# A change to a kernel

A Trainium2 kernel in raw Bass. Each change is traced through the code before it is run; then its result is given, and at the end why.

## The inputs

From the reference program:

~~~python
kernel_name = 'mk_dlrm_tower_d1_rec_r8_ae8b43'
~~~

The reference program's inputs, by name, type and shape:

~~~text
dense_ctx: float32 [512, 16]
ids: int32 [512, 39]
tbl_0: float32 [12500, 16]
tbl_1: float32 [12500, 16]
tbl_2: float32 [1000, 16]
tbl_3: float32 [1250, 16]
tbl_4: float32 [1250, 16]
tbl_5: float32 [1000, 16]
tbl_6: float32 [1250, 16]
tbl_7: float32 [125000, 16]
tbl_8: float32 [125000, 16]
tbl_9: float32 [1000, 16]
tbl_10: float32 [125000, 16]
tbl_11: float32 [125000, 16]
tbl_12: float32 [1250, 16]
tbl_13: float32 [125000, 16]
tbl_14: float32 [1250, 16]
tbl_15: float32 [1000, 16]
tbl_16: float32 [1250, 16]
tbl_17: float32 [12500, 16]
tbl_18: float32 [1000, 16]
tbl_19: float32 [12500, 16]
tbl_20: float32 [125000, 16]
tbl_21: float32 [1250, 16]
tbl_22: float32 [1250, 16]
tbl_23: float32 [12500, 16]
tbl_24: float32 [1000, 16]
tbl_25: float32 [1000, 16]
tbl_26: float32 [12500, 16]
tbl_27: float32 [1250, 16]
tbl_28: float32 [12500, 16]
tbl_29: float32 [125000, 16]
tbl_30: float32 [125000, 16]
tbl_31: float32 [12500, 16]
tbl_32: float32 [125000, 16]
tbl_33: float32 [125000, 16]
tbl_34: float32 [1250, 16]
tbl_35: float32 [12500, 16]
tbl_36: float32 [12500, 16]
tbl_37: float32 [1250, 16]
tbl_38: float32 [1000, 16]
W_top1: float32 [400, 512]
b_top1: float32 [512]
W_top2: float32 [512, 256]
b_top2: float32 [256]
W_top3: float32 [256, 1]
L0_rec_W0: float32 [128, 1521]
L0_rec_b0: float32 [128]
L0_rec_W1: float32 [128, 4992]
L0_rec_b1: float32 [128]
L0_rec_W2: float32 [128, 4992]
L0_rec_b2: float32 [128]
~~~

## The kernel

This version passes the check below. Parts that the changes do not touch are left out, as marked.

~~~python
from contextlib import ExitStack
import numpy as np
import concourse.bass as bass
from concourse import mybir
F32 = mybir.dt.float32
F32R = mybir.dt.float32r
I32 = mybir.dt.int32
ALU = mybir.AluOpType
ACT = mybir.ActivationFunctionType
AX_X = mybir.AxisListType.X
VOCABS = [12500, 12500, 1000, 1250, 1250, 1000, 1250, 125000, 125000, 1000, 125000, 125000, 1250,
          125000, 1250, 1000, 1250, 12500, 1000, 12500, 125000, 1250, 1250, 12500, 1000, 1000, 12500,
          1250, 12500, 125000, 125000, 12500, 125000, 125000, 1250, 12500, 12500, 1250, 1000]
B, FIELDS, D, H = 512, 39, 16, 128
CTX = 16
N1, N2 = 512, 256
COLS = B * D
CW = 512
CHUNKS = COLS // CW
CB = CW // D
HALF_CHUNKS = CHUNKS // 2
# ... lines 22 to 29 stand in the diff
QT = -(-SHIFTS // SPT)
QT_LAST = (SPT - 1) * FIELDS
X_ROWS = FIELDS + SPT * QT - 1
DUP = X_ROWS - FIELDS
# ... lines 34 to 57 stand in the diff
    return range(g * GF, min(FIELDS, (g + 1) * GF))
D_FIELDS = [j for g in D_GROUPS for j in fields_of(g)]
D_ENDS = [sum(len(fields_of(g)) for g in D_GROUPS[:d + 1]) for d in range(ND)]
# ... lines 61 to 67 stand in the diff
    with ExitStack() as stack:
        def sb(name, shape, dt=F32):
            return stack.enter_context(nc.sbuf_tensor(name, shape, dt))
        def ps(name):
            return stack.enter_context(nc.psum_tensor(name, [128, 512], F32))
        def sem(name):
            return stack.enter_context(nc.semaphore(name))
# ... lines 75 to 79 left out
        w0_sb = sb("w0_sb", [PK, QT, H])
# ... lines 81 to 83 left out
        bias_sb = sb("bias_sb", [128, 3])
        bias0d = sb("bias0d", [128, 1])
        bias2d = sb("bias2d", [128, 1])
        b1_rows = sb("b1_rows", [128, H])
        no_bias = sb("no_bias", [128, H])
        bt1_sb = sb("bt1_sb", [128, N1 // 128])
        bt2_sb = sb("bt2_sb", [128, N2 // 128])
        wt3_sb = sb("wt3_sb", [128, N2 // 128])
# ... lines 92 to 108 stand in the diff
        z = sb("z", [128, 3, B])
        w1_sb = g_sb[:, :, 0:H]
        w0b_sb = g_sb[0:PK, 0:QT, H:2 * H]
        h1 = products[:, 0:N1 // 128, :]
        h2 = products[:, N1 // 128:N1 // 128 + N2 // 128, :]
        y_sb = products[0:1, N1 // 128 + N2 // 128, :]
# ... lines 115 to 122 stand in the diff
        rows_picked = sem("rows_picked")
        gathered = [[sem(f"gathered_{half}{buf}") for buf in range(BUFS)] for half in ("first", "second")]
        written = [sem("written_first"), sem("written_second")]
        w0_loaded, late_loaded, small_loaded = sem("w0_loaded"), sem("late_loaded"), sem("small_loaded")
        w1_loaded = [sem(f"w1_loaded{part}") for part in range(3)]
# ... lines 128 to 134 stand in the diff
        transposed, xt_ready = sem("transposed"), sem("xt_ready")
        diag_copied = [sem("diag_copied_first"), sem("diag_copied_second")]
# ... lines 137 to 143 stand in the diff
        mlp_ready, mlp_stored = sem("mlp_ready"), sem("mlp_stored")
        mlp_loaded = sem("mlp_loaded")
        out_written = sem("out_written")
        block = stack.enter_context(nc.Block())
        def gathers_until(m):
            return 16 * HALF_G * (1 if isinstance(m, int) and m < BUFS else m - (BUFS - 2))
        @block.gpsimd
        def _(pool):
            def pick_rows(m, buf):
                ids_now = ids_sb[:, bass.ds(m, 1), :].rearrange("p a g -> p (a g)")
                nc.gpsimd.tensor_tensor(rows_now[:, buf, :], ids_now, bases_sb[:, :], ALU.add
                                        ).then_inc(rows_picked, 1)
                pool.wait_ge(rows_picked, m + 1)
                nc.gpsimd.tensor_tensor(passed[:, :], bases_sb[:, 0:1], bases_sb[:, 0:1], ALU.add)
            def gather(buf, g):
                parts = 128 if g < GATHERS - 1 else LAST_G
                nc.gpsimd.indirect_dma_start(
# ... lines 161 to 178 stand in the diff
                                pool.wait_ge(written[half], 32 * (n + 3))
                                if half == 0:
                                    pool.wait_ge(gathered[1][BUFS - 1], gathers_until(n + 2))
                                    pick_rows(n + 3, BUFS - 1)
                                else:
                                    nc.gpsimd.tensor_tensor(passed[:, :], bases_sb[:, 0:1], bases_sb[:, 0:1],
                                                            ALU.add)
                            gather(BUFS - 1, step)
# ... lines 187 to 197 left out
        def _(sp):
            def value(count):
                return count if isinstance(count, int) else sp.snap(sp.to_reg(count))
            def write_x(m, half, buf):
                there = value(gathers_until(m))
                sp.wait_ge(gathered[half][buf], there)
                def write(row, g0, g1, parts):
                    dst = bass.AP(x_rows.tensor, m * XC + row * CW, [[D, parts], [FPG * CW, g1 - g0], [1, D]])
                    sp.dma_start(dst, emb[0:parts, buf, g0:g1, :]).then_inc(written[half], 16)
                if half == 0:
                    write(0, 0, HALF_G, 128)
                    write(FIELDS, 0, HALF_G, 128)
# ... lines 210 to 241 stand in the diff
            sp.dma_start(ident[:, :], ident_in).then_inc(small_loaded, 16)
            sp.dma_start(mask[:, :], mask_in).then_inc(small_loaded, 16)
# ... lines 244 to 288 stand in the diff
            sp.wait_ge(mlp_stored, N1 // 128 + N2 // 128 + 1)
            sp.dma_start(out, y_sb[:, :]).then_inc(out_written, 16)
# ... lines 291 to 369 stand in the diff
            nc.vector.memset(diag[:, :, :, :], 0.0).then_inc(diag_zeroed, 1)
            dve.wait_ge(small_loaded, 64)
            nc.vector.tensor_scalar(bias0d[:, :], bias_sb[:, 0:1], float(D), None, ALU.mult)
            nc.vector.tensor_scalar(bias2d[:, :], bias_sb[:, 2:3], float(D), None, ALU.mult
                                    ).then_inc(bias_ready, 1)
            for part in range(3):
                j0, j1 = FIELDS * part // 3, FIELDS * (part + 1) // 3
                dve.wait_ge(w1_hi_ready, part + 1)
# ... lines 378 to 419 stand in the diff
                    bank, filled = d_ps[d % D_RING], d_filled
                    if d >= D_RING:
                        pe.wait_ge(vector_added, NDF * q + D_ENDS[d - D_RING])
                    elif not is_zero(q):
# ... lines 424 to 446 stand in the diff
                base = 0 if c0 < HALF_CHUNKS else HB
                pe.wait_ge(g_stored, BLKS * c1)
                if part == 0:
                    pe.wait_ge(late_loaded, 16 * (3 + HALF_CHUNKS))
                else:
                    pe.wait_ge(z3_stored, part)
                for j in range(FIELDS):
                    mm = nc.tensor.matmul(z3_ps[:, 0:(c1 - c0) * CB], w2_sb[:, j, :],
# ... lines 455 to 478 stand in the diff
            pe.wait_ge(w0_ready, 1)
            for t in range(QT):
# ... lines 481 to 495 stand in the diff
            pe.wait_ge(staged_ready, NA * (last_q + 1))
            def mlp1(mt, rows):
                cols = slice(128 * mt, 128 * (mt + 1))
                return nc.tensor.matmul(banks[mt][:, :], wt1_sb[:, rows, cols], z[:, rows, :],
                                        start=False, stop=(rows == 2))
            for mt in range(N1 // 128):
# ... lines 502 to 509 stand in the diff
                mlp1(mt, 1)
            pe.wait_ge(z3_stored, 3)
            for mt in range(N1 // 128):
                mlp1(mt, 2).then_inc(mlp_ready, 1)
            for mt in range(N2 // 128):
# ... lines 515 to 521 stand in the diff
                pe.wait_ge(mlp_stored, N1 // 128 + kt + 1)
                mm = nc.tensor.matmul(g_ps[0:1, :], wt3_sb[:, kt:kt + 1], h2[:, kt, :],
                                      start=(kt == 0), stop=(kt == N2 // 128 - 1))
# ... lines 525 to 573 stand in the diff
            def store_z3(part):
                cols = slice(PARTS[part][0] * CB, PARTS[part][1] * CB)
# ... lines 576 to 601 stand in the diff
                j0, j1 = FIELDS * part // 3, FIELDS * (part + 1) // 3
                nc.scalar.dma_start(w1_sb[:, j0:j1, :], w1[:, j0:j1, :]).then_inc(w1_loaded[part], 16)
            act.wait_ge(small_loaded, 64)
            act.wait_ge(diag_zeroed, 1)
            for i in range(BLKS):
                last = nc.scalar.copy(diag[:, i, :, FIELDS], mask[:, :])
            last.then_inc(diag_set, 1)
            for part in range(3):
                j0, j1 = FIELDS * part // 3, FIELDS * (part + 1) // 3
                act.wait_ge(w1_loaded[part], 16)
                nc.scalar.copy(w1_hi[:, j0:j1, :], w1_sb[:, j0:j1, :]).then_inc(w1_hi_ready, 1)
            store_xt(0, 0)
# ... lines 614 to 637 stand in the diff
def kernel(**inputs):
    import concourse.bacc as bacc
    from concourse.bass_utils import run_bass_kernel_spmd
# ... lines 641 to 644 left out
    first = np.zeros(GATHERS * FPG, np.int32)
# ... lines 646 to 672 left out
    aps = {n.removesuffix("_dram"): nc.dram_tensor(n, v.shape, mybir.dt.from_np(v.dtype), kind="ExternalInput").ap()
           for n, v in arrays.items()}
    aps["x_rows"] = nc.dram_tensor("x_rows", (CHUNKS, XC), F32, kind="Internal").ap()
    aps["out"] = nc.dram_tensor("out_dram", (1, B), F32, kind="ExternalOutput").ap()
# ... lines 677 to 679 left out
~~~

## The check

Each version is built for the chip and then run in the instruction-level simulator with its race detector on. The run must end, and the outputs must be finite and agree with the reference within bounds. A version can fail by a data race, a semaphore race, a deadlock, NaN or inf, wrong values, a read of memory that it has not written, or a refusal by the build. The simulator fills memory that was never written with NaN and refuses most reads of bytes that still belong to an earlier tile.

## Change 1, to the kernel above

~~~diff
--- before.py
+++ after.py
@@ -22,8 +22,6 @@
 HB = B // 2
 BLK_B = 128 // D
 BLKS = CW // 128
-PAIRS = BLKS // 2
-PW = 2 * 128
 SHIFTS = FIELDS // 2 + 1
 SPT = 128 // FIELDS
 PK = SPT * FIELDS
@@ -34,24 +32,34 @@
 XC = X_ROWS * CW
 GF = 512 // H
 GROUPS = -(-FIELDS // GF)
-D_GROUPS = (1, 4, 7, 9)
-A_GROUPS = (0, 2, 3, 5, 6, 8)
+D_GROUPS = (1, 4, 6, 9)
+A_GROUPS = (0, 2, 3, 5, 7, 8)
 ND, NA = len(D_GROUPS), len(A_GROUPS)
-D_RING, A_RING = 2, 3
-ADDS = NA - 2
+D_RING, A_RING = 2, 4
+ADDS = 4
+KEEP = NA - ADDS
+PARTS_LEFT = 2 + KEEP * GF
 PARTS = [(0, HALF_CHUNKS), (HALF_CHUNKS, CHUNKS - 4), (CHUNKS - 4, CHUNKS)]
+PART_AT = {HALF_CHUNKS: 0, CHUNKS - 1: 1}
 FPG = 128 // CB
 GATHERS = -(-FIELDS // FPG)
 HALF_G = GATHERS // 2
 LAST_G = CB * (FIELDS - FPG * (GATHERS - 1))
 BUFS = 3
-L0_AT = {(1, 1): 0, (1, 4): 1, (1, 7): 2, (2, 1): 3, (2, 5): 4, (2, 8): 5, (3, 1): 6}
-TRANSPOSE_AT = (2, 3)
-G_AT = {2: 0, 6: 1}
-PRODUCTS_AT = {(1, 1): [0], (1, 2): [1], (1, 3): [2], (2, 1): [3], (2, 3): [4], (3, 0): [5], (3, 3): [6]}
-FIRST_PRODUCTS_AT = {(0, 2): [0], (0, 3): [1], (1, 0): [2], (1, 1): [3], (1, 2): [4], (1, 3): [5], (2, 1): [6]}
-SECOND_PRODUCTS_AT = {(3, 1): [0, 1], (3, 2): [2, 3], (3, 3): [4, 5, 6]}
-GATHER_AT = {(0, 2): 0, (0, 4): 1, (1, 2): 2, (1, 4): 3, (1, 3): 4, (2, 2): 5, (2, 4): 6, (3, 2): 7, (3, 3): 8, (3, 4): 9}
+L0_AT = {(1, 0): 0, (1, 3): 1, (1, 6): 2, (1, 9): 3, (2, 2): 4, (2, 5): 5, (2, 8): 6}
+LATE_L0_AT = {(1, 8): 0, (2, 0): 1, (2, 2): 2, (2, 5): 3, (2, 8): 4, (3, 0): 5, (3, 2): 6}
+TRANSPOSE_AT, FIRST_TRANSPOSE_AT = (0, 5), (1, 5)
+STORE_XT_AT, FIRST_STORE_XT_AT = (0, 4), (1, 4)
+LAYER2_AT, STORE_Z3_AT = (1, 2), (1, 1)
+G_AT, STORE_G_AT = 7, 5
+REDUCE_AT = 1
+HIGH_X1_AT, LOW_X1_AT, SUM_X1_AT = (3, 3), (3, 2), (0, 0)
+NEXT_PRODUCTS_AT = {(2, 2): 0, (2, 3): 1, (3, 0): 2, (3, 3): 3}
+PRODUCTS_AT = {(0, 2): 4, (0, 3): 5, (1, 0): 6}
+FIRST_PRODUCTS_AT = {(1, 0): 0, (1, 2): 1, (1, 3): 2, (2, 0): 3, (2, 2): 4, (2, 3): 5, (3, 0): 6}
+SECOND_PRODUCTS_AT = {(0, 0): 0, (0, 2): 1, (0, 3): 2, (1, 0): 3, (1, 2): 4, (1, 3): 5, (2, 0): 6}
+FIRST_TILES = 4
+GATHER_AT = {(0, 1): 0, (0, 3): 1, (1, 1): 2, (1, 2): 3, (1, 3): 4, (2, 1): 5, (2, 3): 6, (3, 1): 7, (3, 2): 8, (3, 3): 9}
 W2_STEP = FIELDS // HALF_CHUNKS + 1
 W2_FIRST = FIELDS - W2_STEP * (HALF_CHUNKS - 1)
 def fields_of(g):
@@ -61,7 +69,7 @@
 NDF = len(D_FIELDS)
 def is_zero(count):
     return isinstance(count, int) and count == 0
-assert ND % D_RING == 0 and NA % A_RING == 0 and sorted(D_GROUPS + A_GROUPS) == list(range(GROUPS))
+assert ND % D_RING == 0 and NA * BLKS % A_RING == 0 and sorted(D_GROUPS + A_GROUPS) == list(range(GROUPS))
 assert all(len(fields_of(g)) == GF for g in A_GROUPS) and DUP == FPG * HALF_G and W2_FIRST > 0
 def build(nc, ids, bases, tables, x_rows, w0a, w0b, w1, w2, biases, b1_row, ctx_in, wt1, wt1c, bt1, wt2, bt2, wt3,
           ident_in, mask_in, out):
@@ -92,17 +100,13 @@
         ident = sb("ident", [128, 128])
         mask = sb("mask", [128, BLK_B])
         shifted = sb("shifted", [128, QT, CW])
-        rows3 = sb("rows3", [PK, CW])
+        rows3 = sb("rows3", [PK, 2, CW])
         products = sb("products", [128, QT, CW])
-        x1_hi = sb("x1_hi", [128, CW], F32R)
-        x1_lo = sb("x1_lo", [128, CW], F32R)
+        x1_hi = sb("x1_hi", [128, 2, CW], F32R)
+        x1_lo = sb("x1_lo", [128, 2, CW], F32R)
         xrow = sb("xrow", [FIELDS, CW])
-        xt = sb("xt", [128, BLKS, FIELDS])
-        staged = sb("staged", [128, ADDS, GF, H])
-        staged_last = sb("staged_last", [128, PAIRS, 2, GF, H])
-        sums = sb("sums", [128, PAIRS, 2, GF, H])
-        acc = sb("acc", [128, PAIRS, 2, 2, H])
-        fold = sb("fold", [128, 2, 2, H])
+        xt = sb("xt", [128, 2, BLKS, FIELDS])
+        parts = sb("parts", [128, 2, 2 + NA * GF, H])
         x2t = sb("x2t", [128, 2, H])
         diag = sb("diag", [128, BLKS, BLK_B, FIELDS + 1])
         g_sb = sb("g_sb", [128, FIELDS, HB])
@@ -115,8 +119,8 @@
         wt1_sb = shifted[:, 0:3, :]
         wt2_sb = shifted[:, 3:5, :].rearrange("p a (t n) -> p (a t) n", n=N2)
         wt1c_sb, ctx_sb = shifted[0:CTX, 5, :], shifted[0:CTX, 6, :]
-        quad_ps, misc_ps, g_ps = ps("quad_ps"), ps("misc_ps"), ps("g_ps")
-        xt_ps, z3_ps = misc_ps[:, 0:BLKS * FIELDS], misc_ps[:, 256:512]
+        quad_ps, g_ps = ps("quad_ps"), ps("g_ps")
+        xt_ps, z3_ps = quad_ps[:, 0:BLKS * FIELDS], quad_ps[:, 256:512]
         d_ps = [ps(f"d_ps{r}") for r in range(D_RING)]
         a_ps = [ps(f"a_ps{r}") for r in range(A_RING)]
         ids_loaded = sem("ids_loaded")
@@ -128,7 +132,8 @@
         w0_ready, bias_ready = sem("w0_ready"), sem("bias_ready")
         w1_hi_ready, w1_lo_ready = sem("w1_hi_ready"), sem("w1_lo_ready")
         diag_zeroed, diag_set = sem("diag_zeroed"), sem("diag_set")
-        x_loaded, xrow_loaded = sem("x_loaded"), sem("xrow_loaded")
+        x_loaded = [sem("x_loaded_first"), sem("x_loaded_second")]
+        xrow_loaded = sem("xrow_loaded")
         products_ready, products_used = sem("products_ready"), sem("products_used")
         x1_hi_ready, x1_lo_ready = sem("x1_hi_ready"), sem("x1_lo_ready")
         z1_summed, z1_biased = sem("z1_summed"), sem("z1_biased")
@@ -137,7 +142,6 @@
         d_filled, a_filled = sem("d_filled"), sem("a_filled")
         vector_added, pool_added = sem("vector_added"), sem("pool_added")
         staged_ready = sem("staged_ready")
-        last_added, folded, acc_added = sem("last_added"), sem("folded"), sem("acc_added")
         x2t_ready = sem("x2t_ready")
         g_ready, g_stored = sem("g_ready"), sem("g_stored")
         z3_ready, z3_stored = sem("z3_ready"), sem("z3_stored")
@@ -161,18 +165,19 @@
                     out=emb[0:parts, buf, g, :], out_offset=None, in_=tables[:, :],
                     in_offset=bass.IndirectOffsetOnAxis(ap=rows_now[0:parts, buf, g:g + 1], axis=0),
                 ).then_inc(gathered[g // HALF_G][buf], 16)
-            def add(n, i, a):
+            def add(n, i, k):
                 q = BLKS * n + i
-                pool.wait_ge(staged_ready, NA * q + a + 1)
-                if a > 1:
-                    pool.wait_ge(pool_added, ADDS * q + a - 1)
-                now = sums[:, i // 2, i % 2, :, :]
-                nc.gpsimd.tensor_tensor(now, now, staged[:, a - 1, :, :], ALU.add).then_inc(pool_added, 1)
+                pool.wait_ge(staged_ready, NA * q + KEEP + k + 1)
+                if k >= KEEP:
+                    pool.wait_ge(pool_added, ADDS * q + k - KEEP + 1)
+                now, more = 2 + GF * (k % KEEP), 2 + GF * (KEEP + k)
+                nc.gpsimd.tensor_tensor(parts[:, i % 2, now:now + GF, :], parts[:, i % 2, now:now + GF, :],
+                                        parts[:, i % 2, more:more + GF, :], ALU.add).then_inc(pool_added, 1)
             def body(n, gathering=True):
                 for i in range(BLKS):
-                    for a in range(1, ADDS + 1):
-                        add(n, i, a)
-                        step = GATHER_AT.get((i, a))
+                    for k in range(ADDS):
+                        add(n, i, k)
+                        step = GATHER_AT.get((i, k))
                         if gathering and step is not None:
                             if step in (0, HALF_G):
                                 half = step // HALF_G
@@ -210,32 +215,42 @@
                 else:
                     write(FPG * HALF_G, HALF_G, GATHERS - 1, 128)
                     write(FPG * (GATHERS - 1), GATHERS - 1, GATHERS, LAST_G)
-            def load_x(m):
-                all_written, multiplied = value(32 * (m + 1)), value(QT * m)
+            def load_x(m, u):
+                all_written = value(32 * (m + 1))
+                first_multiplied, multiplied = value(QT * m - QT + FIRST_TILES), value(QT * m)
                 sp.wait_ge(written[0], all_written)
                 sp.wait_ge(written[1], all_written)
                 if not is_zero(m):
-                    sp.wait_ge(products_ready, multiplied)
-                for s in reversed(range(SPT)):
-                    rows = slice(FIELDS * s, FIELDS * (s + 1))
-                    src = bass.AP(x_rows.tensor, m * XC + s * QT * CW, [[CW, FIELDS], [CW, QT], [1, CW]])
-                    sp.dma_start(shifted[rows, :, :], src).then_inc(x_loaded, 16)
-                    src = bass.AP(x_rows.tensor, m * XC, [[CW, FIELDS], [1, CW]])
-                    sp.dma_start(rows3[rows, :], src).then_inc(x_loaded, 16)
+                    sp.wait_ge(products_ready, first_multiplied)
+                halves = ((0, FIRST_TILES), (FIRST_TILES, QT))
+                for half, (t0, t1) in enumerate(halves):
+                    if half == 1 and not is_zero(m):
+                        sp.wait_ge(products_ready, multiplied)
+                    for s in reversed(range(SPT)):
+                        rows = slice(FIELDS * s, FIELDS * (s + 1))
+                        src = bass.AP(x_rows.tensor, m * XC + (s * QT + t0) * CW, [[CW, FIELDS], [CW, t1 - t0], [1, CW]])
+                        sp.dma_start(shifted[rows, t0:t1, :], src).then_inc(x_loaded[half], 16)
+                        if half == 0:
+                            src = bass.AP(x_rows.tensor, m * XC, [[CW, FIELDS], [1, CW]])
+                            sp.dma_start(rows3[rows, u, :], src).then_inc(x_loaded[half], 16)
             def load_xrow(m):
+                all_written, before = value(32 * (m + 1)), value(m)
+                sp.wait_ge(written[0], all_written)
+                sp.wait_ge(written[1], all_written)
                 if not is_zero(m):
-                    sp.wait_ge(transposed, m)
-                src = bass.AP(x_rows.tensor, m * XC, [[CW, FIELDS], [1, CW]])
-                sp.dma_start(xrow[:, :], src).then_inc(xrow_loaded, 16)
-            def copy_diag(P, pair):
-                transposed_now, taken_before = value(P + 1), value(2 * (P - 1))
+                    sp.wait_ge(transposed, before)
+                for r0, r1 in ((DUP, FIELDS), (0, DUP)):
+                    src = bass.AP(x_rows.tensor, m * XC + r0 * CW, [[CW, r1 - r0], [1, CW]])
+                    sp.dma_start(xrow[r0:r1, :], src).then_inc(xrow_loaded, 16)
+            def copy_diag(n, u, pair):
+                transposed_now, taken_before = value(n + 1), value(BLKS * (n - 1) + 2 * pair + 2)
                 sp.wait_ge(xt_ready, transposed_now)
-                if not (isinstance(P, int) and P < 2):
+                if not is_zero(n):
                     sp.wait_ge(g_ready, taken_before)
                 blks = slice(2 * pair, 2 * pair + 2)
                 for b in range(BLK_B):
                     rows = slice(D * b, D * (b + 1))
-                    sp.dma_start(diag[rows, blks, b, 0:FIELDS], xt[rows, blks, :]).then_inc(diag_copied[pair], 16)
+                    sp.dma_start(diag[rows, blks, b, 0:FIELDS], xt[rows, u, blks, :]).then_inc(diag_copied[pair], 16)
             sp.dma_start(ids_sb[:, :, :], ids).then_inc(ids_loaded, 16)
             sp.dma_start(bases_sb[:, :], bases).then_inc(ids_loaded, 16)
             sp.dma_start(bias_sb[:, :], biases).then_inc(small_loaded, 16)
@@ -244,45 +259,46 @@
             sp.dma_start(b1_rows[:, :], b1_row.to_broadcast([128, H])).then_inc(small_loaded, 16)
             write_x(0, 0, 0)
             write_x(0, 1, 0)
-            load_x(0)
             load_xrow(0)
+            load_x(0, 0)
             write_x(1, 0, 1)
             write_x(1, 1, 1)
-            load_x(1)
+            load_xrow(1)
+            load_x(1, 1)
             sp.wait_ge(diag_set, 1)
-            copy_diag(0, 0)
+            copy_diag(0, 0, 0)
             write_x(2, 0, 2)
-            def body(n, loading=True, writing=True, last=False):
+            def body(n, u, loading=True, writing=True, last=False):
                 if loading:
                     write_x(n + 2, 1, 2)
-                    load_x(n + 2)
-                copy_diag(PAIRS * n + 1, 1)
+                    load_xrow(n + 2)
+                    load_x(n + 2, u)
+                copy_diag(n, u, 1)
                 if last:
                     return
-                load_xrow(n + 1)
                 if writing:
                     write_x(n + 3, 0, 2)
-                copy_diag(PAIRS * (n + 1), 0)
-            copy_diag(1, 1)
-            load_xrow(1)
-            write_x(2, 1, 2)
-            load_x(2)
-            write_x(3, 0, 2)
-            copy_diag(PAIRS, 0)
+                copy_diag(n + 1, 1 - u, 0)
+            body(0, 0)
             late = ((bt1_sb[:, :], bt1), (bt2_sb[:, :], bt2), (wt3_sb[:, :], wt3))
             for dst, src in late:
                 sp.dma_start(dst, src).then_inc(late_loaded, 16)
             def load_w2(j, count):
                 sp.dma_start(w2_sb[:, bass.ds(j, count), :], w2[:, bass.ds(j, count), :]).then_inc(late_loaded, 16)
             load_w2(0, W2_FIRST)
-            with sp.Fori(1, HALF_CHUNKS) as n:
-                body(n)
-                load_w2(n * W2_STEP - (W2_STEP - W2_FIRST), W2_STEP)
-            with sp.Fori(HALF_CHUNKS, CHUNKS - 3) as n:
-                body(n)
-            body(CHUNKS - 3, writing=False)
-            body(CHUNKS - 2, loading=False, writing=False)
-            body(CHUNKS - 1, loading=False, writing=False, last=True)
+            body(1, 1)
+            load_w2(W2_FIRST, W2_STEP)
+            with sp.Fori(1, HALF_CHUNKS // 2) as h:
+                for u in range(2):
+                    body(2 * h + u, u)
+                    load_w2((2 * h + u) * W2_STEP - (W2_STEP - W2_FIRST), W2_STEP)
+            with sp.Fori(HALF_CHUNKS // 2, CHUNKS // 2 - 2) as h:
+                for u in range(2):
+                    body(2 * h + u, u)
+            body(CHUNKS - 4, 0)
+            body(CHUNKS - 3, 1, writing=False)
+            body(CHUNKS - 2, 0, loading=False, writing=False)
+            body(CHUNKS - 1, 1, loading=False, writing=False, last=True)
             sp.wait_ge(products_ready, QT * CHUNKS)
             for dst, src in ((wt1_sb, wt1), (wt1c_sb, wt1c), (wt2_sb, wt2), (ctx_sb, ctx_in)):
                 sp.dma_start(dst, src).then_inc(mlp_loaded, 16)
@@ -291,79 +307,61 @@
             sp.wait_ge(out_written, 16)
         @block.vector
         def _(dve):
-            def multiply_l0(m, t):
-                dve.wait_ge(x_loaded, 16 * 2 * SPT * (m + 1))
+            def multiply_l0(m, u, t):
+                if t < FIRST_TILES:
+                    dve.wait_ge(x_loaded[0], 16 * 2 * SPT * (m + 1))
+                else:
+                    dve.wait_ge(x_loaded[1], 16 * SPT * (m + 1))
                 if not is_zero(m):
                     dve.wait_ge(products_used, QT * (m - 1) + t + 1)
-                nc.vector.tensor_tensor(products[0:PK, t, :], shifted[0:PK, t, :], rows3[:, :], ALU.mult
+                nc.vector.tensor_tensor(products[0:PK, t, :], shifted[0:PK, t, :], rows3[:, u, :], ALU.mult
                                         ).then_inc(products_ready, 1)
-            def low_x1(n, pair):
-                cols = slice(PW * pair, PW * (pair + 1))
-                dve.wait_ge(x1_hi_ready, PAIRS * n + pair + 1)
-                nc.vector.scalar_tensor_tensor(x1_lo[:, cols], quad_ps[:, cols], bias_sb[:, 0:1],
-                                               x1_hi[:, cols].bitcast(F32), ALU.add, ALU.subtract
+            def low_x1(n, u):
+                dve.wait_ge(x1_hi_ready, n + 1)
+                nc.vector.scalar_tensor_tensor(x1_lo[:, u, :], quad_ps[:, :], bias_sb[:, 0:1],
+                                               x1_hi[:, u, :].bitcast(F32), ALU.add, ALU.subtract
                                                ).then_inc(x1_lo_ready, 1)
             def sum_x1(n):
                 nc.vector.tensor_reduce(z[:, 0, bass.ds(n * CB, CB)], quad_ps[:, :].rearrange("p (b d) -> p b d", d=D),
                                         AX_X, ALU.add).then_inc(z1_summed, 1)
-            def add_group(n, i, d):
-                q, P, pair, s = BLKS * n + i, PAIRS * n + i // 2, i // 2, i % 2
+            def add_group(n, u, i, d):
+                q = BLKS * n + i
                 dve.wait_ge(d_filled, ND * q + d + 1)
                 if d == 0:
-                    dve.wait_ge(xt_ready, P + 1)
-                    if not (isinstance(P, int) and P < 2):
-                        dve.wait_ge(acc_added, P - 1)
+                    if i == 0:
+                        dve.wait_ge(xt_ready, n + 1)
+                    if not (isinstance(q, int) and q < 2):
+                        dve.wait_ge(x2t_ready, q - 1)
                 for at, j in enumerate(fields_of(D_GROUPS[d])):
                     k = (D_ENDS[d - 1] if d else 0) + at
                     if k >= 2:
                         dve.wait_ge(vector_added, NDF * q + k - 1)
-                    now = acc[:, pair, s, k % 2, :]
+                    now = parts[:, i % 2, k % 2, :]
                     before = b1_rows[:, :] if k == 0 else no_bias[:, :] if k == 1 else now
-                    nc.vector.scalar_tensor_tensor(now, d_ps[d % D_RING][:, H * at:H * (at + 1)], xt[:, i, j:j + 1],
+                    nc.vector.scalar_tensor_tensor(now, d_ps[d % D_RING][:, H * at:H * (at + 1)], xt[:, u, i, j:j + 1],
                                                    before, ALU.mult, ALU.add).then_inc(vector_added, 1)
-            def add_last(P, pair):
-                dve.wait_ge(staged_ready, 2 * NA * (P + 1))
-                dve.wait_ge(pool_added, 2 * ADDS * (P + 1))
-                nc.vector.tensor_tensor(sums[:, pair, :, :, :], sums[:, pair, :, :, :], staged_last[:, pair, :, :, :],
-                                        ALU.add).then_inc(last_added, 1)
-            def fold_sums(P, pair):
-                dve.wait_ge(last_added, P + 1)
-                nc.vector.tensor_tensor(fold[:, :, :, :], sums[:, pair, :, 0:2, :], sums[:, pair, :, 2:4, :], ALU.add
-                                        ).then_inc(folded, 1)
-            def add_acc(P, pair):
-                dve.wait_ge(folded, P + 1)
-                dve.wait_ge(vector_added, 2 * NDF * (P + 1))
-                nc.vector.tensor_tensor(fold[:, :, :, :], fold[:, :, :, :], acc[:, pair, :, :, :], ALU.add
-                                        ).then_inc(acc_added, 1)
-            def finish(P):
-                dve.wait_ge(acc_added, P + 1)
-                if not is_zero(P):
-                    dve.wait_ge(g_ready, 2 * P)
-                nc.vector.tensor_tensor(x2t[:, :, :], fold[:, :, 0, :], fold[:, :, 1, :], ALU.add
-                                        ).then_inc(x2t_ready, 1)
-            def body(n, first=False, last=False, products_at=()):
+            def reduce_parts(n, i):
+                q = BLKS * n + i
+                dve.wait_ge(staged_ready, NA * (q + 1))
+                dve.wait_ge(vector_added, NDF * (q + 1))
+                dve.wait_ge(pool_added, ADDS * (q + 1))
+                if not (isinstance(q, int) and q < 2):
+                    dve.wait_ge(g_ready, q - 1)
+                nc.vector.tensor_reduce(x2t[:, i % 2, :], parts[:, i % 2, 0:PARTS_LEFT, :].rearrange("p k h -> p h k"),
+                                        AX_X, ALU.add).then_inc(x2t_ready, 1)
+            def body(n, u, products_at, first=False, last=False):
                 for i in range(BLKS):
-                    P, pair = PAIRS * n + i // 2, i // 2
                     for d in range(ND):
-                        add_group(n, i, d)
-                        if i % 2 == 0 and not (first and i == 0):
-                            if d == 0:
-                                add_last(P - 1, 1 - pair)
-                            elif d == 1:
-                                fold_sums(P - 1, 1 - pair)
-                            elif d == 2:
-                                add_acc(P - 1, 1 - pair)
-                            else:
-                                finish(P - 1)
-                        if (i, d) == (0, 1):
-                            low_x1(n, 1)
-                        if (i, d) == (0, 3):
+                        add_group(n, u, i, d)
+                        if d == REDUCE_AT and not (first and i == 0):
+                            reduce_parts(n - (i == 0), (i - 1) % BLKS)
+                        if (i, d) == SUM_X1_AT:
                             sum_x1(n)
-                        if (i, d) == (3, 2) and not last:
-                            low_x1(n + 1, 0)
+                        if (i, d) == LOW_X1_AT and not last:
+                            low_x1(n + 1, 1 - u)
                         for m, at in products_at:
-                            for t in at.get((i, d), ()):
-                                multiply_l0(m, t)
+                            if (i, d) in at:
+                                multiply_l0(n + m, (u + m) % 2, at[i, d])
             dve.wait_ge(w0_loaded, 32)
             nc.vector.tensor_tensor(w0_sb[:, :, :], w0_sb[:, :, :], w0b_sb, ALU.add).then_inc(w0_ready, 1)
             nc.vector.memset(no_bias[:, :], 0.0)
@@ -378,42 +376,41 @@
                 nc.vector.tensor_tensor(w1_lo[:, j0:j1, :], w1_sb[:, j0:j1, :], w1_hi[:, j0:j1, :].bitcast(F32),
                                         ALU.subtract).then_inc(w1_lo_ready, 1)
             for t in range(QT):
-                multiply_l0(0, t)
+                multiply_l0(0, 0, t)
             low_x1(0, 0)
-            body(0, first=True, products_at=((1, FIRST_PRODUCTS_AT), (2, SECOND_PRODUCTS_AT)))
-            with dve.Fori(1, CHUNKS - 2) as n:
-                body(n, products_at=((n + 2, PRODUCTS_AT),))
-            body(CHUNKS - 2)
-            body(CHUNKS - 1, last=True)
+            ahead = (1, PRODUCTS_AT), (2, NEXT_PRODUCTS_AT)
+            body(0, 0, [(1, FIRST_PRODUCTS_AT)], first=True)
+            body(1, 1, [(1, SECOND_PRODUCTS_AT), (2, NEXT_PRODUCTS_AT)])
+            with dve.Fori(1, CHUNKS // 2 - 1) as h:
+                for u in range(2):
+                    body(2 * h + u, u, ahead)
+            body(CHUNKS - 2, 0, [(1, PRODUCTS_AT)])
+            body(CHUNKS - 1, 1, [], last=True)
             dve.wait_ge(z1_summed, CHUNKS)
             nc.vector.tensor_scalar(z[:, 0, :], z[:, 0, :], bias0d[:, :], None, ALU.add).then_inc(z1_biased, 1)
-            P = PAIRS * CHUNKS - 1
-            add_last(P, 1)
-            fold_sums(P, 1)
-            add_acc(P, 1)
-            finish(P)
+            reduce_parts(CHUNKS - 1, BLKS - 1)
         @block.tensor
         def _(pe):
             def layer0(m, t):
-                if t == 0 and not is_zero(m):
-                    pe.wait_ge(z1_summed, m)
-                parts = PK if t < QT - 1 else QT_LAST
+                if t == 0:
+                    pe.wait_ge(xt_ready, m + 1)
+                rows = PK if t < QT - 1 else QT_LAST
                 pe.wait_ge(products_ready, QT * m + t + 1)
-                nc.tensor.matmul(quad_ps[:, :], w0_sb[0:parts, t, :], products[0:parts, t, :],
+                nc.tensor.matmul(quad_ps[:, :], w0_sb[0:rows, t, :], products[0:rows, t, :],
                                  start=(t == 0), stop=(t == QT - 1)).then_inc(products_used, 1)
             def wait_for_xrow(m):
-                pe.wait_ge(xrow_loaded, 16 * (m + 1))
+                pe.wait_ge(xrow_loaded, 32 * (m + 1))
                 if not is_zero(m):
-                    pe.wait_ge(xt_ready, PAIRS * m)
+                    pe.wait_ge(z1_summed, m)
             def transposes(m):
                 for i in range(BLKS):
                     mm = nc.tensor.transpose(xt_ps[:, FIELDS * i:FIELDS * (i + 1)],
                                              xrow[:, 128 * i:128 * (i + 1)], ident[0:FIELDS, 0:FIELDS])
                 mm.then_inc(transposed, 1)
-            def layer1(n, i, g):
+            def layer1(n, u, i, g):
                 q = BLKS * n + i
-                if g == 0 and i % 2 == 0:
-                    pe.wait_ge(x1_lo_ready, PAIRS * n + i // 2 + 1)
+                if g == 0 and i == 0:
+                    pe.wait_ge(x1_lo_ready, n + 1)
                 fields = fields_of(g)
                 if g in D_GROUPS:
                     d = D_GROUPS.index(g)
@@ -424,23 +421,23 @@
                         pe.wait_ge(vector_added, NDF * (q - 1) + D_ENDS[ND - D_RING + d])
                 else:
                     a = A_GROUPS.index(g)
-                    bank, filled = a_ps[a % A_RING], a_filled
+                    bank, filled = a_ps[(NA * i + a) % A_RING], a_filled
                     if a >= A_RING or not is_zero(q):
                         pe.wait_ge(staged_ready, NA * q + a - A_RING + 1)
                 cols = slice(128 * i, 128 * (i + 1))
                 for step, (x, w) in enumerate(((x1_hi, w1_hi), (x1_hi, w1_lo), (x1_lo, w1_hi))):
-                    mm = nc.tensor.matmul(bank[:, 0:H * len(fields)], x[:, cols],
+                    mm = nc.tensor.matmul(bank[:, 0:H * len(fields)], x[:, u, cols],
                                           w[:, fields[0]:fields[-1] + 1, :].rearrange("p j h -> p (j h)"),
                                           start=(step == 0), stop=(step == 2))
                 mm.then_inc(filled, 1)
-            def g_block(n, P, pair, s):
-                if s == 0:
-                    pe.wait_ge(diag_copied[pair], 16 * BLK_B * (n + 1))
-                    pe.wait_ge(x2t_ready, P + 1)
-                if not (is_zero(P) and s == 0):
-                    pe.wait_ge(g_stored, 2 * P + s)
-                nc.tensor.matmul(g_ps[:, 0:(FIELDS + 1) * BLK_B], x2t[:, s, :],
-                                 diag[:, 2 * pair + s, :, :].rearrange("p b j -> p (b j)"),
+            def g_block(n, i):
+                q = BLKS * n + i
+                pe.wait_ge(diag_copied[i // 2], 16 * BLK_B * (n + 1))
+                pe.wait_ge(x2t_ready, q + 1)
+                if not is_zero(q):
+                    pe.wait_ge(g_stored, q)
+                nc.tensor.matmul(g_ps[:, 0:(FIELDS + 1) * BLK_B], x2t[:, i % 2, :],
+                                 diag[:, i, :, :].rearrange("p b j -> p (b j)"),
                                  start=True, stop=True).then_inc(g_ready, 1)
             def layer2(part):
                 c0, c1 = PARTS[part]
@@ -455,24 +452,27 @@
                                           g_sb[:, j, c0 * CB - base:c1 * CB - base],
                                           start=(j == 0), stop=(j == FIELDS - 1))
                 mm.then_inc(z3_ready, 1)
-            def body(n, first=False, last=False, part=None):
+            def body(n, u, first=False, last=False):
+                part = PART_AT.get(n) if isinstance(n, int) else None
+                l0_at = LATE_L0_AT if first or part is not None else L0_AT
+                transpose_at = FIRST_TRANSPOSE_AT if first else TRANSPOSE_AT
                 for i in range(BLKS):
-                    P, pair = PAIRS * n + i // 2, i // 2
-                    if i == 2 and part is not None:
-                        pe.wait_ge(xt_ready, PAIRS * (n + 1))
-                        layer2(part)
                     for g in range(GROUPS):
-                        if not last and (i, g) == TRANSPOSE_AT:
+                        if not last and (i, g) == transpose_at:
                             wait_for_xrow(n + 1)
-                            if part is not None:
+                        if part is not None and (i, g) == LAYER2_AT:
+                            if not last:
+                                pe.wait_ge(xt_ready, n + 2)
+                            layer2(part)
+                        layer1(n, u, i, g)
+                        if not last and (i, g) == transpose_at:
+                            transposes(n + 1)
+                        if not last and (i, g) in l0_at:
+                            if part is not None and l0_at[i, g] == 0:
                                 pe.wait_ge(z3_stored, part + 1)
-                        layer1(n, i, g)
-                        if not last and (i, g) in L0_AT:
-                            layer0(n + 1, L0_AT[i, g])
-                        if not last and (i, g) == TRANSPOSE_AT:
-                            transposes(n + 1)
-                        if i % 2 == 1 and g in G_AT and not (first and i == 1):
-                            g_block(n - (pair == 0), P - 1, 1 - pair, G_AT[g])
+                            layer0(n + 1, l0_at[i, g])
+                        if g == G_AT and not (first and i == 0):
+                            g_block(n - (i == 0), (i - 1) % BLKS)
             pe.wait_ge(small_loaded, 64)
             wait_for_xrow(0)
             transposes(0)
@@ -481,15 +481,20 @@
                 layer0(0, t)
             pe.wait_ge(diag_set, 1)
             pe.wait_ge(w1_lo_ready, 3)
-            body(0, first=True)
-            with pe.Fori(1, HALF_CHUNKS) as n:
-                body(n)
-            body(HALF_CHUNKS, part=0)
-            with pe.Fori(HALF_CHUNKS + 1, CHUNKS - 1) as n:
-                body(n)
-            body(CHUNKS - 1, last=True, part=1)
-            banks = [quad_ps, d_ps[0], d_ps[1], a_ps[0]]
-            last_q, last_p = BLKS * CHUNKS - 1, PAIRS * CHUNKS - 1
+            body(0, 0, first=True)
+            body(1, 1)
+            with pe.Fori(1, HALF_CHUNKS // 2) as h:
+                for u in range(2):
+                    body(2 * h + u, u)
+            body(HALF_CHUNKS, 0)
+            body(HALF_CHUNKS + 1, 1)
+            with pe.Fori(HALF_CHUNKS // 2 + 1, CHUNKS // 2 - 1) as h:
+                for u in range(2):
+                    body(2 * h + u, u)
+            body(CHUNKS - 2, 0)
+            body(CHUNKS - 1, 1, last=True)
+            banks = [d_ps[0], d_ps[1], a_ps[0], a_ps[1]]
+            last_q = BLKS * CHUNKS - 1
             pe.wait_ge(mlp_loaded, 16 * 4)
             pe.wait_ge(z1_biased, 1)
             pe.wait_ge(vector_added, NDF * (last_q + 1))
@@ -502,8 +507,7 @@
                 nc.tensor.matmul(banks[mt][:, :], wt1c_sb[:, 128 * mt:128 * (mt + 1)], ctx_sb[:, :],
                                  start=True, stop=False)
                 mlp1(mt, 0)
-            for s in range(2):
-                g_block(CHUNKS - 1, last_p, 1, s)
+            g_block(CHUNKS - 1, BLKS - 1)
             layer2(2)
             pe.wait_ge(g_stored, BLKS * CHUNKS)
             for mt in range(N1 // 128):
@@ -515,7 +519,7 @@
                 for kt in range(N1 // 128):
                     if mt == 0:
                         pe.wait_ge(mlp_stored, kt + 1)
-                    mm = nc.tensor.matmul(a_ps[1 + mt][:, :], wt2_sb[:, kt, 128 * mt:128 * (mt + 1)], h1[:, kt, :],
+                    mm = nc.tensor.matmul(a_ps[2 + mt][:, :], wt2_sb[:, kt, 128 * mt:128 * (mt + 1)], h1[:, kt, :],
                                           start=(kt == 0), stop=(kt == N1 // 128 - 1))
                 mm.then_inc(mlp_ready, 1)
             for kt in range(N2 // 128):
@@ -525,49 +529,33 @@
             mm.then_inc(mlp_ready, 1)
         @block.scalar
         def _(act):
-            def high_x1(n, pair):
-                P = PAIRS * n + pair
-                cols = slice(PW * pair, PW * (pair + 1))
+            def high_x1(n, u):
                 act.wait_ge(products_used, QT * (n + 1))
-                if pair == 1:
-                    act.wait_ge(x1_lo_ready, P)
-                if not (isinstance(n, int) and n == 0):
-                    act.wait_ge(d_filled, 2 * ND * (P - 1))
-                nc.scalar.activation(x1_hi[:, cols], quad_ps[:, cols], ACT.Identity, bias=bias_sb[:, 0:1]
+                nc.scalar.activation(x1_hi[:, u, :], quad_ps[:, :], ACT.Identity, bias=bias_sb[:, 0:1]
                                      ).then_inc(x1_hi_ready, 1)
-            def store_xt(n, pair):
-                P = PAIRS * n + pair
-                blks = slice(2 * pair, 2 * pair + 2)
+            def store_xt(n, u):
                 act.wait_ge(transposed, n + 1)
-                if not (isinstance(n, int) and n == 0):
-                    act.wait_ge(vector_added, 2 * NDF * (P - 1))
-                    act.wait_ge(diag_copied[pair], 16 * BLK_B * n)
-                nc.scalar.copy(xt[:, blks, :], xt_ps[:, 2 * pair * FIELDS:2 * (pair + 1) * FIELDS]
-                               .rearrange("p (i j) -> p i j", j=FIELDS)).then_inc(xt_ready, 1)
-            def stage(n, i, a):
-                q, P, pair, s = BLKS * n + i, PAIRS * n + i // 2, i // 2, i % 2
+                if not (isinstance(n, int) and n < 2):
+                    act.wait_ge(vector_added, NDF * BLKS * (n - 1))
+                    act.wait_ge(diag_copied[0], 16 * BLK_B * (n - 1))
+                    act.wait_ge(diag_copied[1], 16 * BLK_B * (n - 1))
+                nc.scalar.copy(xt[:, u, :, :], xt_ps.rearrange("p (i j) -> p i j", j=FIELDS)).then_inc(xt_ready, 1)
+            def stage(n, u, i, a):
+                q = BLKS * n + i
                 act.wait_ge(a_filled, NA * q + a + 1)
                 if a == 0:
-                    act.wait_ge(xt_ready, P + 1)
-                    target = sums[:, pair, s, :, :]
-                    if not (isinstance(P, int) and P < 2):
-                        act.wait_ge(folded, P - 1)
-                elif a == NA - 1:
-                    target = staged_last[:, pair, s, :, :]
-                    if not (isinstance(P, int) and P < 2):
-                        act.wait_ge(last_added, P - 1)
-                else:
-                    target = staged[:, a - 1, :, :]
-                    if not is_zero(q):
-                        act.wait_ge(pool_added, ADDS * (q - 1) + a)
+                    if i == 0:
+                        act.wait_ge(xt_ready, n + 1)
+                    if not (isinstance(q, int) and q < 2):
+                        act.wait_ge(x2t_ready, q - 1)
                 for at, j in enumerate(fields_of(A_GROUPS[a])):
-                    last = nc.scalar.activation(target[:, at, :], a_ps[a % A_RING][:, H * at:H * (at + 1)],
-                                                ACT.Copy, scale=xt[:, i, j:j + 1])
+                    last = nc.scalar.activation(parts[:, i % 2, 2 + GF * a + at, :],
+                                                a_ps[(NA * i + a) % A_RING][:, H * at:H * (at + 1)],
+                                                ACT.Copy, scale=xt[:, u, i, j:j + 1])
                 last.then_inc(staged_ready, 1)
-            def store_g(n, pair, s, half):
-                P = PAIRS * n + pair
-                col = n * CB + (2 * pair + s) * BLK_B
-                act.wait_ge(g_ready, 2 * P + s + 1)
+            def store_g(n, i, half):
+                col = n * CB + i * BLK_B
+                act.wait_ge(g_ready, BLKS * n + i + 1)
                 g = g_ps[:, 0:(FIELDS + 1) * BLK_B].rearrange("p (b j) -> p j b", b=BLK_B)
                 nc.scalar.copy(g_sb[:, :, bass.ds(col - half * HB, BLK_B)], g[:, 0:FIELDS, :])
                 nc.scalar.copy(z[:, 1, bass.ds(col, BLK_B)], g[:, FIELDS, :]).then_inc(g_stored, 1)
@@ -576,26 +564,20 @@
                 act.wait_ge(z3_ready, part + 1)
                 nc.scalar.activation(z[:, 2, cols], z3_ps[:, 0:cols.stop - cols.start], ACT.Identity, bias=bias2d[:, :]
                                      ).then_inc(z3_stored, 1)
-            def body(n, half, first=False, last=False, half_before=None, part=None):
+            def body(n, u, half, first=False, last=False, half_before=None):
+                part = PART_AT.get(n) if isinstance(n, int) else None
                 for i in range(BLKS):
-                    pair = i // 2
                     for a in range(NA):
-                        stage(n, i, a)
-                        if (i, a) == (0, 0):
-                            high_x1(n, 1)
-                        if (i, a) == (0, 2):
-                            store_xt(n, 1)
-                        if (i, a) == (2, 0) and part is not None:
+                        stage(n, u, i, a)
+                        if part is not None and (i, a) == STORE_Z3_AT:
                             store_z3(part)
-                        if (i, a) == (3, 2) and not last:
-                            high_x1(n + 1, 0)
-                        if (i, a) == (3, 3) and not last:
-                            store_xt(n + 1, 0)
-                        if a in (2, 5) and i % 2 == 1 and not (first and i == 1):
-                            if pair == 0:
-                                store_g(n - 1, 1, a == 5, half if half_before is None else half_before)
-                            else:
-                                store_g(n, 0, a == 5, half)
+                        if (i, a) == (FIRST_STORE_XT_AT if first else STORE_XT_AT) and not last:
+                            store_xt(n + 1, 1 - u)
+                        if (i, a) == HIGH_X1_AT and not last:
+                            high_x1(n + 1, 1 - u)
+                        if a == STORE_G_AT and not (first and i == 0):
+                            before = half if half_before is None or i > 0 else half_before
+                            store_g(n - (i == 0), (i - 1) % BLKS, before)
             nc.scalar.dma_start(w0_sb[:, :, :], w0a).then_inc(w0_loaded, 16)
             nc.scalar.dma_start(w0b_sb, w0b).then_inc(w0_loaded, 16)
             for part in range(3):
@@ -614,24 +596,28 @@
             act.wait_ge(bias_ready, 1)
             high_x1(0, 0)
             act.wait_ge(w1_lo_ready, 3)
-            body(0, 0, first=True)
-            with act.Fori(1, HALF_CHUNKS) as n:
-                body(n, 0)
-            body(HALF_CHUNKS, 1, half_before=0, part=0)
-            with act.Fori(HALF_CHUNKS + 1, CHUNKS - 1) as n:
-                body(n, 1)
-            body(CHUNKS - 1, 1, last=True, part=1)
-            for s in range(2):
-                store_g(CHUNKS - 1, 1, s, 1)
+            body(0, 0, 0, first=True)
+            body(1, 1, 0)
+            with act.Fori(1, HALF_CHUNKS // 2) as h:
+                for u in range(2):
+                    body(2 * h + u, u, 0)
+            body(HALF_CHUNKS, 0, 1, half_before=0)
+            body(HALF_CHUNKS + 1, 1, 1)
+            with act.Fori(HALF_CHUNKS // 2 + 1, CHUNKS // 2 - 1) as h:
+                for u in range(2):
+                    body(2 * h + u, u, 1)
+            body(CHUNKS - 2, 0, 1)
+            body(CHUNKS - 1, 1, 1, last=True)
+            store_g(CHUNKS - 1, BLKS - 1, 1)
             store_z3(2)
-            banks = [quad_ps, d_ps[0], d_ps[1], a_ps[0]]
+            banks = [d_ps[0], d_ps[1], a_ps[0], a_ps[1]]
             for mt in range(N1 // 128):
                 act.wait_ge(mlp_ready, mt + 1)
                 nc.scalar.activation(h1[:, mt, :], banks[mt][:, :], ACT.Relu, bias=bt1_sb[:, mt:mt + 1]
                                      ).then_inc(mlp_stored, 1)
             for mt in range(N2 // 128):
                 act.wait_ge(mlp_ready, N1 // 128 + mt + 1)
-                nc.scalar.activation(h2[:, mt, :], a_ps[1 + mt][:, :], ACT.Relu, bias=bt2_sb[:, mt:mt + 1]
+                nc.scalar.activation(h2[:, mt, :], a_ps[2 + mt][:, :], ACT.Relu, bias=bt2_sb[:, mt:mt + 1]
                                      ).then_inc(mlp_stored, 1)
             act.wait_ge(mlp_ready, N1 // 128 + N2 // 128 + 1)
             nc.scalar.copy(y_sb[:, :], g_ps[0:1, :]).then_inc(mlp_stored, 1)
~~~

### Trace

1. Hunks in order.
 - Constants: PAIRS and PW go. D_GROUPS is (1,4,6,9), A_GROUPS is (0,2,3,5,7,8), A_RING 4, ADDS 4, KEEP 2, PARTS_LEFT 10. New schedule tables.
 - Buffers: rows3, x1_hi, x1_lo and xt are doubled by parity u; `parts` [128,2,26,128] replaces staged, staged_last, sums, acc and fold.
 - PSUM: misc_ps goes; xt_ps and z3_ps become columns of quad_ps. Banks are quad, g, 2 d, 4 a = 8.
 - Semaphores: x_loaded splits in two; last_added, folded, acc_added go.
 - Pool: adds inside parts. SP: load_x in halves, xrow in two DMAs, diag per parity.
 - Vector, tensor, scalar: bodies by u, reduce_parts, new places for layer 0, transposes and layer 2.

2. Space. CHUNKS = 512*16/512 = 16, BLKS = 4, QT = ceil(20/3) = 7. Removed per partition: staged 4*4*128*4 = 8192 bytes, staged_last 8192, sums 8192, acc 4096, fold 2048: 30720. Added: parts 2*26*128*4 = 26624, rows3 2048, x1_hi and x1_lo 4096, xt 4*39*4 = 624: 33392. Growth is 2672 bytes. The lines left out (75 to 83) hold other buffers, so the total must be tried: w0_sb 3584, shifted and products 14336 each, diag 4*8*40*4 = 5120, g_sb 39*256*4 = 39936, z 6144, ident 512, mask 32, xrow 2048, b1_rows and no_bias 1024; w1_hi, w1_lo and w2_sb, if 39*128 of 4 bytes, 19968 each, 59904; x2t 1024. With emb 3*10*16*4 = 1920 at least, the sum is about 33392 + 2048 + 4096 + 624 + 149920, near 190 KB against about 208 KiB. No refusal shows, although hidden sizes keep the total unformed.

3. Group sizes: GF = 4, GROUPS = 10, group 9 has 3 fields and is in D. NDF = 15, D_ENDS = 4,8,12,15. NA*BLKS = 24, divisible by 4. The asserts hold.

4. A ring: slot (6i+a)%4. Over a chunk 24 fills, so the slot is the global count modulo 4. Fill F = 6q+a waits staged_ready >= F-3, i.e. fill F-4 staged. For q = 0, a < 4 skips. In body(0), i=1 a=0: q = 1, waits 3: fill 2 is staged, slot 2. Right. stage uses the same slot.

5. Is parts safe? Columns 0,1 from vector; 2..25 from scalar. Group a lands at 2+4a. Pool k=0: now 2, more 10: needs staged 6q+3 (groups 0..2). k=1: now 6, more 14, staged 6q+4. k=2: now 2, more 18, staged 6q+5, pool_added >= 4q+1, so k=0 complete. k=3: now 6, more 22, pool_added >= 4q+2. Left: 2..9 plus 0,1 = 10 = PARTS_LEFT. Reuse at q+2: stage waits x2t_ready >= q-1, meaning reduce q-2 done, which had waited pool_added 4(q-1). The same bound guards add_group. Later groups a>0 are issued behind that wait. Closed by `act.wait_ge(x2t_ready, q - 1)`.

6. Does the reduce order hold without deadlock? reduce_parts(q-1) is issued in vector after d=1 of q, waits staged 6q, vector 15q, pool 4q, g_ready >= (q-1)-1 = q-2, i.e. g_block q-3 done, which read the same x2t half. Scalar's staging of q+1 needs x2t_ready q, i.e. reduce(q-1): vector needs only d=1 of q. PE for q emits groups 0..9; g_block(q-1) after group 7 waits x2t_ready q: needs reduce(q-1), which needs d=1 filled (group 4) and pool. Fine. Scalar's store_g(q-1) follows stage a=5 of q, group 8, past the group 7 point. No cycle: group 8 follows g_block, and g_block waits g_stored q-1, issued by scalar in block q-1.

7. The quad_ps bank. xt_ps takes columns 0..155, z3 256..511. Order for chunk m: low_x1(m), sum_x1(m), transposes(m+1), store_xt(m+1), layer0(m+1), high_x1(m+1), low_x1(m+1). transposes(m+1) waits z1_summed m+1 through wait_for_xrow(n+1) with m = n+1: z1_summed >= n+1 means sum_x1(n) done; sum_x1 follows low_x1(n) in Vector order, and high_x1 precedes low. layer0 t=0 waits xt_ready m+1. So PE and scalar are ordered. Are Vector sum and low concurrent with scalar high? low waits high; high waits products_used, layer0 waits the store, after z1_summed. Ordered.

8. Does the transpose wait deadlock? Vector's sum_x1(n) sits at (0,0) after add_group(n,0,0), needing d group 1. PE waits at (0,5) before layer1(0,0,5), past group 1. Good. But the wait stands before group 5; scalar store_xt(n+1) follows stage a=4 (group 7) for STORE_XT_AT (0,4). Layer0 starts at (1,0), after. For first, transposes (1,5), store (1,4), LATE l0 starts (1,8); group 7 is filled before 8. high_x1(n+1) at (3,3) after stage a=3 (group 5) of i=3; late layer0 t=6 is at (3,2), normal (2,8). low_x1 at vector (3,2) after group 6. Low needs high; high needs products_used; all earlier on PE. PE ring: group 8 at i=3 needs fill 6q+5-4, a=1. Group 9 needs vector d=1; fine.

9. Products. Late l0 t=0 at (1,8) of chunk 0 needs products (1,t): FIRST_PRODUCTS (1,0) t=0 ... (3,0) t=6. Layer0 t=6 at PE (3,2): vector's (3,0) needs group 1. t=4 at (2,8) needs (2,2), group 6; t=5 at (3,0) needs vector (2,3), group 9 of i=2, issued before. t=3 at (2,5) needs (2,0). t=2 at (2,2) needs (1,3). t=1 at (2,0) needs vector (1,2). Fine. Vector at (1,0) waits products_used 1, done. In chunk 1 SECOND: t=0 (0,0) … t=6 (2,0); layer0(2) t=0 at (1,0): ok; t=6 at (2,8): ok; t=3 at (1,9) needs (0,3); t=4 at (2,2) needs (1,0).
 Then NEXT: m = 3 with t=0 at (2,2) in chunk 1 waits products_used 7*2+1 = 15: layer0(2,0), issued at (1,0). t=3 at (3,3) waits 18: (1,9). Loop: PRODUCTS t=4 at (0,2), waits 7*2+5 = 19 of chunk 2's layer0; fine. products_ready order: at chunk 1, 7*2 = 14 used by chunk 0..1, SECOND adds 7, NEXT 4. In the PART chunk n=8, LATE l0: layer0(9) t=6 at PE (3,2) while NEXT in vector body 8 (m=10): t=0 at (2,2) waits products_used 7*9+1, layer0(9,0) at (1,8): before. t=1 (2,3) waits t=1 at (2,0). t=2 at (3,0) waits t=2 at (2,2). t=3 at (3,3) waits t=3 at (2,5). No cycle.

10. Loading. load_x(m) first half waits products_ready 7m-3, i.e. tiles 0..3 of chunk m-1 multiplied; shifted 0..3 is then free. rows3 half u was last read by chunk m-2. Good. x_loaded[0] counts 6 DMAs per chunk: 16*2*3; [1] 3. SP may be issuing load_x(m+1) while DMAs for m fly? It waits products of m, which waited the full count. Sound. QT-FIRST_TILES = 3 tiles; source offset (s*QT+t0)*CW. Right. The multiply reads product of chunk m from u = (u+m)%2 and SP load_x(n+2,u). In vector body `(u + m) % 2` matches.
 In SP, body(n): load_xrow(n+2) waits transposed n+2, PE chunk n+1 at (0,5). Then copy_diag(n,u,1). Does copy_diag(n,1) reach too late? g_block(n, 2) runs in PE chunk n at (3,7) and waits diag_copied[1] for n, but SP is blocked before it on `transposed` >= n+2.

11. Follow that: load_xrow(2) in body(0): `before = value(m)` = 2: transposed >= 2 means transposes(0) and (1) done. transposes(1) is in PE chunk 0 at (1,5). In general transposes(n+1) is in chunk n at (0,5), so transposed n+2 comes in chunk n. Step 10 misplaced it. load_x(n+2,u) waits products_ready 7(n+2)-3 = tiles 0..3 of chunk n+1, and then 7(n+2), all of n+1. For n = 0: FIRST ends at vector (3,0) in chunk 0. copy_diag(0,0,1) then follows vector (3,0), which needs PE group 1 of i=3; g_block(0,2) comes at (3,7). Vector (3,0) sits after reduce_parts(1) and before; it needs add_group (3,0): x2t_ready q-1 = 2, reduce 1, done at (2,1). Fine. For n = 1: SECOND finishes (2,0). Middle: chunk n+1 finishes at (1,0). Good.
 copy_diag(n+1,0) follows write_x(n+3,0), waiting gathered. Gather for n+3 is done by pool in body n: step 0..9 over i=0..3. First half (step 0-4) ends at (1,3). Second half of n+3 step 5.. at (2,1) waits written[0] ... for `written[half] >= 32*(n+3)`, i.e. earlier chunk n+2's writes, done by write_x(n+2,1) at SP body n start. pool step 0 at (0,1) waits written[0] 32(n+3): chunk n+2's first half, in SP body n-1. Fine. copy_diag(n+1,0) needs g_ready 4n+2: g_block(n,1) at PE chunk n (2,7). Pair 1: taken 4(n-1)+4 = 4n, g_block(n-1,3) at chunk n (0,7). Diag zone safe.

12. xrow. Race: store of row pieces by 32 per chunk with two DMAs; load m+1 waits transposed, which waited 32(m). Sound. Rows 0..DUP-1 and DUP..38: which regions of x_rows hold fields? write puts group g0.. at row 0 (0..HALF_G*FPG-1), copies at FIELDS, second half at row FPG*HALF_G = DUP. FPG = 128/32 = 4, HALF_G 5, DUP 20. All written.

13. xt reuse: store_xt(n>=2) at chunk n-1's (0,4) waits vector_added 60(n-1) (chunk n-2 done) and diag_copied both 16*8*(n-1). Scalar's own staging of n-2 reads xt earlier; in order, the accesses finish before since x2t waits of later blocks cover them: stage (n-1,0,0) waits x2t_ready 4(n-1)-1, reduce of block 4(n-1)-2, whose staged_ready covers through that block; block 4n-5's reads are on the same engine. For those, stage (n-1,0,3) waits a_filled 6q+4 with q = 4n-4, and that fill waited staged_ready 6q, which covers block 4n-5. diag_copied[1] for n-2 is SP body n-2; reached. SP body(n-2) precedes copy; no cycle with load_x(n), which needs vector work in chunk n-2.

14. x1 reuse: high_x1(n+1,1-u) has no d_filled wait now. x1_hi half 1-u was last read by PE in chunk n-1. Scalar has passed a_filled in chunk n at i=3, later PE completions in program order, so chunk n-1's matmuls are done. x1_lo half: low_x1 waits d_filled of chunk n. Closed by `act.wait_ge(a_filled, NA * q + a + 1)`.

15. Layer 2: PART_AT {8:0, 15:1}. At (1,2) of chunk 8 waits xt_ready 10: store_xt(9) at scalar (0,4) of chunk 8. PE z3 writes quad_ps after the store and sum. g_stored BLKS*c1 = 32: store_g(7,3) at scalar (0,5) of chunk 8, group 8. Fine. z3 width: (8)*32 = 256 columns. store_z3 at scalar (1,1), after stage a=1 = group 2 of i=1, which PE emits after layer2 at (1,2). The fill of group 2 comes after layer2; fine. layer0 t=0 waits z3_stored 1 at (1,8). Late_loaded 16*(3+8): load_w2 W2_FIRST plus n=1..7: 8 loads; step 39//8+1 = 5, first 4, offset n*5-1. Good; late loop covers h 1..3, n 2..7. z3 for part 0 starts while quad was otherwise idle. Chunk 15: last; vector sum_x1(15) at (0,0) reads quad_ps. layer2(1) at (1,2) waits g_stored BLKS*12 = 48 and z3_stored 1. In the last chunk `if not last: pe.wait_ge(xt_ready, ...)` is skipped, and wait_for_xrow is also skipped. Is layer2(1) ordered behind sum_x1(15)? PE's d ring: group 4 (d=1) at i=0 fill waits vector_added of q-1; group 6 (d=2) waits vector_added 15q+4, d=0 of (0,0), issued before sum_x1. Group 9 waits 15q+8: add_group(15,0,1) completed, issued after sum_x1 on Vector. PE group 9 of i=0 is before (1,2). That orders by completion of a later Vector instruction in a strict FIFO queue; also reduce_parts(14,3) follows, and g_block at (0,7) waits x2t_ready 60 there. Whether the race detector accepts in-order completion on one engine for reads is the question; transposes elsewhere use z1_summed explicitly, but the kernel's before-version relied on the same style for x1. PSUM reads on one engine retire in order.

16. Final: banks d_ps0, d_ps1, a_ps0, a_ps1 after staged_ready and vector_added waits; layer2(2) in quad_ps waits z3_stored 2; h2 in a_ps 2,3; products reused for h1 after layer0 finished. mlp `pe.wait_ge(g_stored, 64)` precedes. g_ps reuse for y is covered by it. Reduce operand via rearranged view, free-axis only, is legal; bound fp32.

17. diag_copied gate at pair 0: SP issues copy_diag(n+1,0) with count 128(n+2). Waits for n+1's start; consecutive copies are separated by g_ready, which followed the wait. Pair 0 for n+1 waits g_ready 4n+2, after diag_copied[0] 128(n+1). Closed.

18. No fault stands. The riskiest access is layer2(1) into quad_ps after sum_x1(15), held by the d-ring wait on `vector_added`. The forecast is a pass, with that FIFO order and the hidden space total as residual risk.

Verdict before the run: it passes the check (chance of passing: 75 in 100).

### Result

The version passed the check. It also gave the right result on a Trainium2 chip.

## Why change 1 passed

A near version deadlocked:

~~~text
DeadlockException: Deadlock detected!
simulate(): machine quiescent with 42 timeline(s) still parked — deadlock:
  core 0 I-1478: parked on SemWait { wait: SyncWait { sync_type: semaphore, id: 135, ant_name: Some("d_filled"), wait_mode: sem_ge_imm, wait_value: Some(12), wait_reg: None }, receive_overhead_ns: 11 }
  core 0 I-211: parked on SemWait { wait: SyncWait { sync_type: semaphore, id: 139, ant_name: Some("staged_ready"), wait_mode: sem_ge_imm, wait_value: Some(21), wait_reg: None }, receive_overhead_ns: 35 }
[cut]
~~~

From that version to this one (the hunks that bear on the fault; 6 others are left out):

~~~diff
--- before.py
+++ after.py
@@ -48,5 +48,5 @@
 BUFS = 3
 L0_AT = {(1, 0): 0, (1, 3): 1, (1, 6): 2, (1, 9): 3, (2, 2): 4, (2, 5): 5, (2, 8): 6}
-LATE_L0_AT = {(1, 8): 0, (2, 0): 1, (2, 2): 2, (2, 4): 3, (2, 6): 4, (2, 8): 5, (3, 2): 6}
+LATE_L0_AT = {(1, 8): 0, (2, 0): 1, (2, 2): 2, (2, 5): 3, (2, 8): 4, (3, 0): 5, (3, 2): 6}
 TRANSPOSE_AT, FIRST_TRANSPOSE_AT = (0, 5), (1, 5)
 STORE_XT_AT, FIRST_STORE_XT_AT = (0, 4), (1, 4)
~~~

The tightest place is chunk 0, where PE and Vector feed each other. `FIRST_PRODUCTS_AT` puts product 5 of chunk 1 at `(2, 3)`, after `add_group` for d = 3, so Vector first needs group 9 of block 2: `d_filled` 4*2 + 3 + 1 = 12. PE consumes that product in `layer0(1, 5)`, waiting `products_ready` 7 + 5 + 1 = 13. This version sets `(3, 0): 5` in `LATE_L0_AT`, so PE has already issued group 9 of block 2.

The near version had `(2, 8): 5`. PE would stop after group 8, before group 9, waiting for 13; Vector would wait for group 9 before making that product. The message prints `d_filled` 12, which fits Vector there. `staged_ready` 21 likely is Pool at block 3, k = 0: 6*3 + 2 + 0 + 1. Pool at block 3 means all six A groups of block 2 were staged, group 8 included, so PE was past group 8. The wait on 13 itself is likely among the cut lines.

The rule comes from the code: a queue that waits on a later result of its own cannot proceed. The other late positions hold: product 4 at Vector `(2, 2)` needs group 6, and PE wants it after group 8; product 6 at `(3, 0)` needs group 1 of block 3, and PE wants it after group 2.

The trace in hindsight. Step 9 decided it: "t=5 at (3,0) needs vector (2,3), group 9 of i=2, issued before" is the order the near version broke.

Step 9 also errs: "t=3 at (1,9) needs (0,3)" should be `(1, 0)`, and "t=4 at (2,2) needs (1,0)" should be `(1, 2)`, by `SECOND_PRODUCTS_AT`; both are still early enough.

Step 10's "PE chunk n+1 at (0,5)" is false: `transposed` n+2 is reached in chunk n, as step 11 sets right.

Two slips change nothing. In step 11, gather step 5 belongs to the second half, so `written[half]` there is `written[1]`, not `written[0]`. In step 12, `load_xrow(m + 1)` waits for `transposes(m)`, which waited for `xrow_loaded` 32(m+1), not 32(m).

Step 2 rested on left-out buffer sizes; the passing build settles that space suffices. The pass also settles step 15's doubt over `sum_x1` and `layer2(1)` for the race detector, and the chip gave the right result.

To carry over. When schedule tables that interleave a producer queue and a consumer queue change, check for each entry, in the first chunk's special tables too, that the consumer has already issued every group the producer must see before making that item.
